# A change to a kernel

A Trainium2 kernel in raw Bass. Each change is traced through the code before it is run; then its result is given, and at the end why.

## The inputs

From the reference program:

~~~python
kernel_name = 'mk_seq_postln_d1_jaxref_r4_1a40e1'
_drawn_inputs = setup_inputs
def setup_inputs(seed: int=0):
    np.random.seed(seed)
    _w = jnp.asarray
    def _L0_attn_setup():
        import jax, jax.numpy as jnp
        import numpy as np
        import math
        B, N, E, D = (4, 2048, 256, 64)
        key = jax.random.key(seed)
        kx, kq, kk, kv, ko = jax.random.split(key, 5)
        x = jax.random.normal(kx, (B, N, E), dtype=jnp.float32)
        wq = jnp.sign(jax.random.normal(kq, (D, E), dtype=jnp.float32)) / math.sqrt(E)
        wk = jnp.sign(jax.random.normal(kk, (D, E), dtype=jnp.float32)) / math.sqrt(E)
        wv = jnp.sign(jax.random.normal(kv, (D, E), dtype=jnp.float32)) / math.sqrt(E)
        wo = jnp.sign(jax.random.normal(ko, (E, D), dtype=jnp.float32)) / math.sqrt(D)
        return {'x': x, 'wq': wq, 'wk': wk, 'wv': wv, 'wo': wo}
    _L0_attn_in = _L0_attn_setup()
    def _L0_ffn_setup():
        import jax, jax.numpy as jnp
        import numpy as np
        D_IN, D_HID = (256, 1024)
        def _ternary(key, shape):
            return jax.random.randint(key, shape, -1, 2).astype(jnp.float32)
        def _tlin(x, w, s):
            return jnp.einsum('bsi,oi->bso', x, w) * s
        key = jax.random.key(seed)
        ks = jax.random.split(key, 12)
        inv = lambda fan: 1.0 / np.sqrt(fan).astype(np.float32)
        return {'x': jax.random.normal(ks[0], (4, 512, D_IN), dtype=jnp.float32), 'w1_w': _ternary(ks[1], (D_HID, D_IN)), 'w1_s': jax.random.uniform(ks[2], (D_HID,), dtype=jnp.float32) * inv(D_IN), 'w2_w': _ternary(ks[3], (D_HID, D_IN)), 'w2_s': jax.random.uniform(ks[4], (D_HID,), dtype=jnp.float32) * inv(D_IN), 'h1_w': _ternary(ks[5], (D_HID, D_HID)), 'h1_s': jax.random.uniform(ks[6], (D_HID,), dtype=jnp.float32) * inv(D_HID), 'h2_w': _ternary(ks[7], (D_HID, D_HID)), 'h2_s': jax.random.uniform(ks[8], (D_HID,), dtype=jnp.float32) * inv(D_HID), 'w3_w': _ternary(ks[9], (D_IN, D_HID)), 'w3_s': jax.random.uniform(ks[10], (D_IN,), dtype=jnp.float32) * inv(D_HID)}
    _L0_ffn_in = _L0_ffn_setup()
    _d = {'L0_attn_x': _L0_attn_in['x'], 'L0_attn_wq': _L0_attn_in['wq'], 'L0_attn_wk': _L0_attn_in['wk'], 'L0_attn_wv': _L0_attn_in['wv'], 'L0_attn_wo': _L0_attn_in['wo'], 'L0_ffn_w1_w': _L0_ffn_in['w1_w'], 'L0_ffn_w1_s': _L0_ffn_in['w1_s'], 'L0_ffn_w2_w': _L0_ffn_in['w2_w'], 'L0_ffn_w2_s': _L0_ffn_in['w2_s'], 'L0_ffn_h1_w': _L0_ffn_in['h1_w'], 'L0_ffn_h1_s': _L0_ffn_in['h1_s'], 'L0_ffn_h2_w': _L0_ffn_in['h2_w'], 'L0_ffn_h2_s': _L0_ffn_in['h2_s'], 'L0_ffn_w3_w': _L0_ffn_in['w3_w'], 'L0_ffn_w3_s': _L0_ffn_in['w3_s']}
    _x0 = _d['L0_attn_x']
    _d['L0_attn_x'] = jax.random.normal(jax.random.fold_in(jax.random.key(seed), 1), (1, 4096, 256), dtype=_x0.dtype)
    del _x0
    return _d
def setup_inputs(seed=0):
    import zlib
    import numpy as np
    out = dict(_drawn_inputs(seed))
    spreads = {}
    factors = {'L0_ffn_w1_w': 8.0,
     'L0_ffn_w1_s': 8.0,
     'L0_ffn_w2_w': 8.0,
     'L0_ffn_w2_s': 8.0,
     'L0_ffn_h1_w': 8.0,
     'L0_ffn_h1_s': 8.0,
     'L0_ffn_h2_w': 8.0,
     'L0_ffn_h2_s': 8.0,
     'L0_ffn_w3_w': 8.0,
     'L0_ffn_w3_s': 8.0}
    for name, (base, spread) in spreads.items():
        noise = np.random.default_rng([zlib.crc32(name.encode()), seed]).standard_normal(out[name].shape)
        drawn = base * np.exp(spread * noise) if base else spread * noise
        out[name] = jnp.asarray(drawn.astype(out[name].dtype))
    for name, factor in factors.items():
        out[name] = (out[name] * factor).astype(out[name].dtype)
    return out
~~~

## The kernel

This version passes the check below. Parts that the changes do not touch are left out, as marked.

~~~python
import math
import concourse.bass as bass
from concourse import mybir
from contextlib import ExitStack
P = 128
TOK, E, D, HID = 4096, 256, 64, 1024
BLK = 512
NB = TOK // BLK
NP = NB // 2
TPB = BLK // P
EC = E // P
HC = HID // P
HALF = HID // 2
KH = HC // 2
EPS = 1e-5
CTX_SCALE = math.sqrt(3.0 / D)
NCST = 2
WCH = 1024
W1_AT, W2_AT = 0, EC * HID
NPROD = 7
USES = 18
SLOTS = 3
NU = 2 * KH
BITS = 3 * KH
BIT_ORDER = [("wkv", 0), ("wq", 0), ("whole", 0), ("w12", 0), ("w12", 1), ("whole", 1), ("sums", 0), ("whole", 2), ("whole", 3),
             ("whole", 4), ("sums", 1), ("sums", 2), ("sums", 3), ("whole", 5), ("sums", 4),
             ("whole", 6), ("whole", 7), ("sums", 5), ("sums", 6), ("sums", 7), ("w3", 0), ("w3", 1)]
def n_bits(what, i):
    upto = BIT_ORDER.index((what, i)) + 1
    return sum(2 if kind == "sums" else 1 for kind, _ in BIT_ORDER[:upto])
WARM_START = 7
TR1_AFTER = 4
ACT_TILES = (1, 3)
KV_ACT = (5, 6)
FLAGS = 7
Q_BANK = (4, 5, 6, 7, 4, 6, 7, 4)
KV_BANK = (0, 1, 3, 0, 1, 3, 0, 1)
def quarters(p):
    return (0, 1, 2, 3, 4, 5) if p % 2 == 0 else (1, 0, 3, 2, 5, 4)
def homes(p, l):
    a, b, c, d, e, f = quarters(p)
    return (a, b, c, d, e, f) if l == 0 else (f, e, b, a, c, d)
def slot_of(p, u):
    return (u - 2 if p == NP - 1 and u >= 16 else u) % SLOTS
def operand_home(p, u):
    if u < 2 * NPROD:
        x11, x21, x12, x22, t2, _ = homes(p, u // NPROD)
        return (x11, x21, t2, x11, x21, x12, x22)[u % NPROD]
    x11, x21, _, _, t2, c11 = homes(p, 1)
    return (c11, t2, x11, x21)[u - 2 * NPROD]
def build(nc, xT_in, xr_in, wkv_src, wq_in, wo_in, w1_in, w2_in, h1_in, h2_in, w3_src, sc_in, s3_in, out):
    f32, f32r, i32, u16 = mybir.dt.float32, mybir.dt.float32r, mybir.dt.int32, mybir.dt.uint16
    ALU, ACT, AX = mybir.AluOpType, mybir.ActivationFunctionType, mybir.AxisListType
    ctx = ExitStack()
    with ctx:
        def sem(name):
            return ctx.enter_context(nc.semaphore(name))
        width = {f32: 4, f32r: 4, i32: 4, mybir.dt.bfloat16: 2, mybir.dt.uint8: 1}
        first = -(-nc.sbuf_base // 32) * 32
        top = [first]
        def sb(name, shape, dt=f32):
            at = top[0]
            top[0] = at + -(-math.prod(shape[1:]) * width[dt] // 32) * 32
            assert top[0] <= nc.sbuf_usable_end
            return nc.alloc_sbuf_tensor_at(name, shape, dt, offset=at)
        def over(name, at, shape, dt=f32):
            return nc.alloc_sbuf_tensor_at(name, shape, dt, offset=at)
# ... lines 68 to 75 left out
        U = sb("U", [P, 2, KH, BLK])
        r_at = top[0]
        R = [sb(f"R{i}", [P, 2, KH, BLK], f32r) for i in range(SLOTS)]
# ... lines 79 to 107 left out
        ET = over("ET", q_at + 6144, [D, 2, D])
# ... lines 109 to 125 left out
        ps = ctx.enter_context(nc.psum_tensor("ps", [P, 8, BLK], f32))
        A, B = 0, 4
        q_dram = nc.dram_tensor("q_dram", (P, NB - 4, BLK), f32, kind="Internal").ap()
        w3_dram = nc.dram_tensor("w3_dram", (P, HC * E), f32, kind="Internal").ap()
        combos = nc.dram_tensor("combos", (P, 2, NPROD, KH, HALF), f32, kind="Internal").ap()
# ... lines 131 to 146 left out
        flagsum, fsum_done, flag_done = sem("flagsum"), sem("fsum_done"), sem("flag_done")
# ... lines 148 to 154 left out
        trhi_done, trlo_done = sem("trhi_done"), sem("trlo_done")
# ... lines 156 to 165 left out
        norm_done = [sem(f"norm_done{i}") for i in range(2)]
# ... lines 167 to 176 left out
        def n_prod(L, n, j):
            return 4 * (NPROD * L + n) + j + 1
        def n_xlo(f):
            return (1, NB)[f] if f < 2 else f
        def n_split(p, u, c):
            return KH * (USES * p + u) + c + 1
        def n_t(L, i):
            return 16 * L + i + 1
        def t_of(n, c):
            return {2: 2 * c + 1, 3: 8 + c, 4: 12 + c, 5: 2 * c}[n]
        def n_copy(L, i, j):
            return 12 * L + 4 * i + j + 1
        def n_add(L, i, j):
            return 12 * L + 4 * i + j + 1
        def n_gelu(L, i, j):
            return 16 * L + 4 * i + j + 1
        Q_HERE = 32
        def xf_rows(b):
            return 16 if b < 4 else 48
        UNIT_STORED = 32
        def rows_bank(b):
            if b < NB - 2:
                return A + 2 * (b % 2)
            return B + 2 * (b % 2)
        def rows_of(b):
            at = rows_bank(b)
            return ps[:, at:at + 2, :].rearrange("p a n -> p (a n)").rearrange("p (t e) -> p t e", e=E)
        def tail_rows(q):
            return ps[:, (B + 2, B + 3, A, A + 1)[q], 0:E]
        def tiles_of(x):
            return x.rearrange("p (t c n) -> p c t n", c=EC, t=TPB)
        def low_halves(ap):
            return ap.bitcast(u16).rearrange("p (n two) -> p n two", two=2)[:, :, 0]
        def flag_at(s):
            bank = (A + 3, B, B + 3, A + 3, B + 3, A + 3, B)[s]
            return ps[0:1, bank, 0:(2, 2, KH, 2 * KH, KH, 2 * KH, 4 * BITS)[s]]
        block = ctx.enter_context(nc.Block())
        @block.sync
        def _(sp):
            sources = (h1_in, h2_in)
            def load_xT(f):
                sp.dma_start(xT[f][:, :], xT_in[:, f * TPB * E:(f + 1) * TPB * E]).then_inc(xT_here[f], 16)
            def store_q(b):
                sp.wait_ge(q_raw, b - 1)
                sp.dma_start(q_dram[:, b - 4, :], q_stage[b - 4][:, :]).then_inc(q_stored, 16)
            def load_q(b):
                sp.wait_ge(q_stored, 16 * (NB - 4))
                sp.dma_start(xr[:, b % 4, 0:BLK], q_dram[:, b - 4, :]).then_inc(xf_in[b % 4], 16)
            def load_rows(b):
                sp.dma_start(xr[:, b % 4, :], xr_in[:, b * TPB * E:(b + 1) * TPB * E]).then_inc(xf_in[b % 4], 16)
            def load_rows_late(b):
                sp.wait_ge(qlo_done, b + 1)
                if b == 2:
                    sp.wait_ge(unit_out[4], UNIT_STORED)
                    sp.wait_ge(bits_done, n_bits("sums", 4))
                load_rows(b)
            def stage_w12(i):
                at = i * EC * HID
                sp.dma_start(w12_stage[:, at:at + EC * HID], (w1_in, w2_in)[i]).then_inc(w12_staged[i], 16)
            def load_w12(i):
                at = i * EC * HID
                sp.wait_ge(w12_staged[i], 16)
                sp.dma_start(w12[:, at:at + EC * HID].bitcast(f32), w12_stage[:, at:at + EC * HID]).then_inc(w12_in[i], 16)
            def relay_hidden(l, h):
                src = sources[l].rearrange("p (h i n) -> p h i n", h=2, i=KH)[:, :, :, 0:HALF]
                sp.dma_start(combos[:, l, 5 + h, :, :], src[:, h, :, :]).then_inc(hidden_relayed[l][h], 16)
            def load_unit(i):
                if i >= 6:
                    sp.wait_ge(l1_tile, 2 * HC * (i - 5))
                if 3 <= i <= 4:
                    sp.wait_ge(w12_in[i - 3], 16)
                    sp.wait_ge(bits_done, n_bits("w12", i - 3))
                src = sources[i // KH].rearrange("p (h i n) -> p h i n", h=2, i=KH)[:, :, i % KH, :]
                sp.dma_start(unit[i][:, :, :].rearrange("p (h a) n -> p h (a n)", h=2), src).then_inc(unit_in[i], 16)
            def store_unit(i):
                sp.wait_ge(combos_made, i + 1)
                sp.dma_start(combos[:, i // KH, 0:4, i % KH, :], unit[i][:, :, :]).then_inc(unit_out[i], 16)
                sp.dma_start(combos[:, i // KH, 4, i % KH, :], beside[i][:, :]).then_inc(unit_out[i], 16)
            def load_ring(g):
                L, n = g // NPROD, g % NPROD
                if g >= SLOTS:
                    sp.wait_ge(prod, n_prod((g - SLOTS) // NPROD, (g - SLOTS) % NPROD, KH - 1))
                if L < 2 and n < 2:
                    sp.wait_ge(hidden_relayed[L][n], 16)
                if L < 2 and n == 2:
                    for i in range(L * KH, (L + 1) * KH):
                        sp.wait_ge(unit_out[i], UNIT_STORED)
                sp.dma_start(ring[:, g % SLOTS, :, :].bitcast(f32), combos[:, L % 2, combo_of[n], :, :]).then_inc(ring_in[g % SLOTS], 16)
            def store_block(b):
                if b == NB - 2:
                    sp.wait_ge(tail_norm, TPB)
                else:
                    sp.wait_ge(norm_done[1], b + 1)
                sp.dma_start(out[:, b * TPB * E:(b + 1) * TPB * E], xr[:, b % 4, :]).then_inc(stored[b % 2], 16)
            sp.dma_start(xT[0][:, 0:E], xT_in[:, 0:E]).then_inc(x_first, 16)
# ... lines 272 to 356 left out
        def _(pool):
            nc.gpsimd.memset(ident[:, :], 0.0).then_inc(made, 1)
            pool.wait_ge(made, 1)
            nc.gpsimd.affine_select(out=ident[:, :], in_=ident[:, :], compare_op=ALU.not_equal, fill=1.0, base=0,
                                    pattern=[[-1, P]], channel_multiplier=1).then_inc(made, 1)
# ... lines 362 to 365 left out
            nc.gpsimd.memset(lowf[:, :, :], 0.0).then_inc(made, 1)
            pool.wait_ge(made, 7)
            def combine_first(i):
                w11, w21, _, w22 = (unit[i][:, a, :] for a in range(4))
                pool.wait_ge(unit_in[i], 16)
                pool.wait_ge(bits_done, n_bits("whole", i))
                if i >= 6:
                    pool.wait_ge(h_made, 2 * HC)
                nc.gpsimd.tensor_tensor(beside[i][:, :], w11, w21, ALU.subtract).then_inc(combo_step, 1)
                pool.wait_ge(combo_step, 3 * i + 1)
                nc.gpsimd.tensor_tensor(w21, w21, w22, ALU.add).then_inc(combo_step, 1)
            def combine_second(i):
                w11, w21, w12_, _ = (unit[i][:, a, :] for a in range(4))
                pool.wait_ge(combo_step, 3 * i + 2)
                nc.gpsimd.tensor_tensor(w11, w21, w11, ALU.subtract).then_inc(combo_step, 1)
                pool.wait_ge(combo_step, 3 * i + 3)
                nc.gpsimd.tensor_tensor(w12_, w12_, w11, ALU.subtract).then_inc(combos_made, 1)
            def combine(i):
                combine_first(i)
                combine_second(i)
            def inverse_deviation(ln, n):
                k = (n - ln) % 2
                pool.wait_ge(aggr_done[ln], n)
                nc.gpsimd.tensor_tensor(ve[ln][:, k, :], mv[ln][:, k, :, 1], eps[:, :], ALU.add).then_inc(ve_done[ln], 1)
                pool.wait_ge(ve_done[ln], n)
                nc.gpsimd.tensor_tensor(rstd[ln][:, k, :], ve[ln][:, k, :], nhalf[:, :], ALU.pow).then_inc(rstd_done[ln], 1)
            def lo_of_last(c):
                p, u = NP - 1, 16
                r = R[slot_of(p, u)]
                pool.wait_ge(hi_done, n_split(p, u, c))
                nc.gpsimd.tensor_tensor(r[:, 1, c, :], quarter[operand_home(p, u)][:, c, :], r[:, 0, c, :].bitcast(f32),
                                        ALU.subtract).then_inc(lo_tail, 1)
            def shift_of_block():
                pool.wait_ge(tile_norm[0], ACT_TILES[0])
                nc.gpsimd.tensor_tensor(shift[:, 0, :], mv[1][:, 0, :, 0], nones[:, :], ALU.mult).then_inc(shift_half, 1)
                pool.wait_ge(shift_half, 1)
                pool.wait_ge(rstd_done[1], NB - 1)
                nc.gpsimd.tensor_tensor(shift[:, 0, :], shift[:, 0, :], rstd[1][:, 0, :], ALU.mult).then_inc(shift_done, 1)
            def shift_of_tile(ln, q):
                pool.wait_ge(tile_rstd[ln], q + 1)
                nc.gpsimd.tensor_scalar(shift[:, ln, q:q + 1], mv[ln][:, ln, q, 0:1], rstd[ln][:, ln, q:q + 1], -1.0,
                                        ALU.mult, ALU.mult).then_inc(shift_done, 1)
            def inverse_deviation_tilewise(ln):
                for q in range(TPB):
                    pool.wait_ge(tile_aggr[ln], q + 1)
                    nc.gpsimd.tensor_tensor(ve[ln][:, ln, q:q + 1], mv[ln][:, ln, q, 1:2], eps[:, 0:1], ALU.add).then_inc(tile_ve[ln], 1)
                    pool.wait_ge(tile_ve[ln], q + 1)
                    nc.gpsimd.tensor_tensor(rstd[ln][:, ln, q:q + 1], ve[ln][:, ln, q:q + 1], nhalf[:, 0:1], ALU.pow).then_inc(tile_rstd[ln], 1)
                    if q < ACT_TILES[ln]:
                        shift_of_tile(ln, q)
            def quarter_made(p, l, which, c):
                if l == 0:
                    pool.wait_ge(h_made, HC * (2 * p + which // 2) + KH * (which % 2) + c + 1)
                else:
                    pool.wait_ge(gelu_done, n_gelu(2 * p, (0, 1, 3, 2)[which], c))
            def differences(p, l):
                L = 2 * p + l
                x11, _, x12, x22, t2 = (quarter[i] for i in homes(p, l)[:5])
                for c in range(KH):
# ... lines 425 to 427 left out
                    quarter_made(p, l, 3, c)
                    pool.wait_ge(t_done, n_t(L, 2 * c))
                    if l == 1:
                        pool.wait_ge(lo_done, n_split(p, 5, c))
                    elif p > 0:
                        pool.wait_ge(lo_done, n_split(p - 1, 16, c))
                    else:
                        pool.wait_ge(unit_out[0], UNIT_STORED)
                        pool.wait_ge(bits_done, n_bits("sums", 0))
                    nc.gpsimd.tensor_tensor(t2[:, c, :], x22[:, c, :], x12[:, c, :], ALU.subtract).then_inc(t_done, 1)
            def further_differences(p, l):
                L, u0 = 2 * p + l, NPROD * l
                x11, x21, _, _, t2 = (quarter[i] for i in homes(p, l)[:5])
                for c in range(KH):
                    pool.wait_ge(lo_done, n_split(p, u0, c))
                    pool.wait_ge(t_done, n_t(L, 2 * c + 1))
                    nc.gpsimd.tensor_tensor(x11[:, c, :], t2[:, c, :], x11[:, c, :], ALU.subtract).then_inc(t_done, 1)
                for c in range(KH):
                    pool.wait_ge(lo_done, n_split(p, u0 + 1, c))
                    nc.gpsimd.tensor_tensor(x21[:, c, :], x21[:, c, :], t2[:, c, :], ALU.subtract).then_inc(t_done, 1)
            combine(0)
            inverse_deviation_tilewise(0)
            combine(1)
            inverse_deviation(0, 1)
            combine(2)
            combine(3)
            combine(4)
            for p in range(NP):
                differences(p, 0)
                if p > 0:
                    inverse_deviation(1, 2 * p)
                further_differences(p, 0)
                if p == 0:
                    for i in range(KH + 1, NU):
                        combine(i)
                differences(p, 1)
                if p < NP - 1:
                    inverse_deviation(0, 2 * p + 2)
                    inverse_deviation(0, 2 * p + 3)
                further_differences(p, 1)
                if p == NP - 1:
                    for c in range(KH):
                        lo_of_last(c)
                inverse_deviation(1, 2 * p + 1)
            shift_of_block()
            inverse_deviation_tilewise(1)
        @block.scalar
        def _(act):
            taken = [0]
            def bits(src, s, col):
                if taken[0]:
                    act.wait_ge(bits_done, taken[0])
                taken[0] += 1
                n = math.prod(src.shape[1:])
                dst = junk[:, 0:n] if len(src.shape) == 2 else junk[:, 0:n].rearrange("p (a n) -> p a n", a=src.shape[1])
                nc.scalar.activation(dst, src, ACT.Copy, accum_out=lowf[:, s, col:col + 1]).then_inc(bits_done, 1)
            def bits_of_wkv():
                bits(low_halves(wkv[:, :, :].rearrange("p c n -> p (c n)")), 0, BITS - 2)
            def copy_kv(f):
                act.wait_ge(kv_ready, f + 1)
                act.wait_ge(et_ready, f - 3)
                nc.scalar.copy(kv[f % 4][:, :], ps[:, KV_BANK[f], :]).then_inc(act_kv_out, 1)
            def copy_kvt(f):
                act.wait_ge(kvt_ready, f - 1)
                nc.scalar.copy(kvT[f % 2][:, :], ps[:, KV_BANK[f], :]).then_inc(kvt_out, 1)
            def bits_of_wq():
                bits(low_halves(wq[:, :, :].rearrange("p c n -> p (c n)")), 0, BITS - 1)
            def high_x(f):
                act.wait_ge(xT_here[f], 16)
                if f == 0:
                    act.wait_ge(x_first, 16)
                nc.scalar.copy(xhi[f].rearrange("p c (t n) -> p c t n", t=TPB), tiles_of(xT[f])).then_inc(xhi_done, 1)
            def bits_of_w12(i):
                act.wait_ge(w12_staged[i], 16)
                bits(low_halves(w12_stage[:, i * EC * HID:(i + 1) * EC * HID]), 0, i)
            def bits_of_whole(i):
                act.wait_ge(unit_in[i], 16)
                bits(unit[i][:, 0:3:2, :].bitcast(u16).rearrange("p a (n two) -> p a n two", two=2)[:, :, :, 0], 1 + i // KH, i % KH)
            def bits_of_sums(i, parts=range(2)):
                act.wait_ge(combos_made, i + 1)
                if 0 in parts:
                    bits(low_halves(unit[i][:, :, :].rearrange("p a n -> p (a n)")), 1 + i // KH, KH + 2 * (i % KH))
                if 1 in parts:
                    bits(low_halves(beside[i][:, :]), 1 + i // KH, KH + 2 * (i % KH) + 1)
            def bits_of_w3(h):
                act.wait_ge(w3_in, 16)
                bits(low_halves(w3[:, h * KH:(h + 1) * KH, :].rearrange("p k e -> p (k e)")), 3, h)
            def raw_q(b):
                act.wait_ge(q_ready, b + 1)
                nc.scalar.copy(xr[:, b, 0:BLK] if b < 4 else q_stage[b - 4][:, :], ps[:, Q_BANK[b], :]).then_inc(q_raw, 1)
# ... lines 518 to 529 left out
            def hi_of_transposed(b, bank):
                act.wait_ge(tr_ready, b + 1)
                if b in (2, 3):
                    act.wait_ge(unit_out[b + 4], UNIT_STORED)
                for c in range(EC):
                    nc.scalar.copy(x1T[b % 2][:, 0, c, :], ps[:, bank + c, :]).then_inc(trhi_done, 1)
            def normalise_tile(ln, b, q, n, done):
                y = xr[:, b % 4, q * E:(q + 1) * E]
                act.wait_ge(shift_done, n)
                nc.scalar.activation(y, y, ACT.Identity, bias=shift[:, b % 2, q:q + 1], scale=rstd[ln][:, b % 2, q:q + 1]).then_inc(done, 1)
            def silu(beta, j, base):
                act.wait_ge(l1_tile, 2 * HC * beta + 2 * j + 1)
                if beta > 0 or j >= 2:
                    act.wait_ge(h_made, HC * beta + j - 1)
                if beta == 2 and j == 0:
                    act.wait_ge(unit_out[6], UNIT_STORED)
                    act.wait_ge(unit_out[7], UNIT_STORED)
                nc.scalar.activation(sg[:, j % 2, :], ps[:, base + (2 * j) % 4, :], ACT.Silu, scale=sc[:, 0, j:j + 1]).then_inc(silu_done, 1)
            def slot_free(p, u):
                if p == NP - 1 and u >= 16:
# ... lines 550 to 564 left out
            def hi(p, u, c):
# ... lines 566 to 570 left out
                elif u < NPROD:
                    beta, at = {0: (2 * p, 0), 1: (2 * p, KH), 6: (2 * p + 1, KH)}[n]
                    act.wait_ge(h_made, HC * beta + at + c + 1)
                else:
                    act.wait_ge(gelu_done, n_gelu(2 * p, {0: 0, 1: 1, 6: 2}[n], c))
# ... lines 576 to 621 left out
            def hidden(p, l):
                L, u0 = 2 * p + l, NPROD * l
                more = p < NP - 1
                if L == 1:
                    bits_of_sums(7)
                for j in range(KH):
                    copy_out(L, 0, j)
                    hi(p, u0 + 2, j)
                if L == 0:
                    hi_of_q(2)
                    hi_of_q(3)
                    bits_of_whole(5)
                for j in range(KH):
                    gelu(p, l, 0, j)
                    hi(p, u0 + 3, j)
                for j in range(KH):
                    copy_out(L, 1, j)
                    hi(p, u0 + 4, j)
                    if L == 0 and 1 <= j <= 2:
                        bits_of_sums(4, range(j - 1, j))
                if L == 0:
                    bits_of_whole(6)
                for j in range(KH):
                    copy_out(L, 2, j)
                    hi(p, u0 + 5, j)
                    if L == 0 and j == 1:
                        bits_of_whole(7)
                if more:
                    for i in range(2):
                        if L == 0:
                            continue
                        if l == 0:
                            hi_of_q(2 * p + 2 + i)
                        else:
                            hi_of_transposed(2 * p + 2 + i, A + 2 * i)
                for j in range(KH):
                    gelu(p, l, 1, j)
                    hi(p, u0 + 6, j)
                if L == 0:
                    bits_of_sums(5)
                if L == 1:
                    for h in range(2):
                        bits_of_w3(h)
                for j in range(KH):
                    gelu(p, l, 2, j)
                    hi(p, u0 + 7, j)
                if l == 1 and not more:
                    for c in range(KH):
                        hi(p, u0 + 8, c)
                    for c in range(KH):
                        hi(p, u0 + 9, c)
                if L == 0:
                    bits_of_sums(6)
                for j in range(KH):
                    gelu(p, l, 3, j)
                    if l == 0:
                        hi(p, u0 + 8, j)
                    elif not more:
                        hi(p, u0 + 10, j)
# ... lines 681 to 759 left out
        def _(dve):
            def flag_out(s):
                dve.wait_ge(flagsum, s + 1)
                nc.vector.tensor_reduce(fsum[:, s:s + 1], flag_at(s), AX.X, ALU.max).then_inc(fsum_done, 1)
                dve.wait_ge(fsum_done, s + 1)
                nc.vector.tensor_scalar(flag[:, s:s + 1], fsum[:, s:s + 1], 0.0, None, ALU.is_gt).then_inc(flag_done, 1)
            def lo_of_q(b):
                lower = slice(D, 2 * D)
                raw = ps[lower, Q_BANK[b], :] if b < 2 else xr[lower, b % 4, 0:BLK]
                dve.wait_ge(qhi_done, b + 1)
                nc.vector.tensor_tensor(qs[b % 2][lower, :], raw, qs[b % 2][lower, :].bitcast(f32), ALU.subtract).then_inc(qlo_done, 1)
            def low_x(f):
                if f < 2:
                    dve.wait_ge(kv_ready, f + 1)
                dve.wait_ge(xhi_done, f + 1)
                nc.vector.tensor_tensor(tiles_of(xlo[f]), tiles_of(xT[f]), xhi[f].bitcast(f32).rearrange("p c (t n) -> p c t n", t=TPB),
                                        ALU.subtract).then_inc(xlo_done, 1)
            def lo_of_transposed(b, bank):
                for c in range(EC):
                    dve.wait_ge(trhi_done, b * EC + (c + 1))
                    nc.vector.tensor_tensor(x1T[b % 2][:, 1, c, :], ps[:, bank + c, :], x1T[b % 2][:, 0, c, :].bitcast(f32),
                                            ALU.subtract).then_inc(trlo_done, 1)
            def residual1(b, bank):
                dve.wait_ge(op_ready, b)
                dve.wait_ge(xf_in[b % 4], xf_rows(b))
                nc.vector.tensor_tensor(xr[:, b % 4, :], ps[:, bank:bank + 2, :].rearrange("p a n -> p (a n)"),
                                        xr[:, b % 4, :], ALU.add).then_inc(sum_done[0], 1)
            def residual2(b):
                if b == 0:
                    dve.wait_ge(s3_here, 16)
                if b % 2 == 0:
                    dve.wait_ge(w3a, b // 2 + 1)
                else:
                    dve.wait_ge(w3b, b // 2 + 1)
                nc.vector.tensor_tensor(scaled, rows_of(b), s3b[:, :].unsqueeze(1).broadcast_to([P, TPB, E]),
                                        ALU.mult).then_inc(w3_used, 1)
                dve.wait_ge(w3_used, b + 1)
                nc.vector.tensor_tensor(xr[:, b % 4, :], scaled.rearrange("p t e -> p (t e)"), xr[:, b % 4, :],
                                        ALU.add).then_inc(sum_done[1], 1)
            def stats(ln, b, n, tiles=range(TPB)):
                y = xr[:, b % 4, :].rearrange("p (t e) -> p t e", e=E)
                dve.wait_ge(sum_done[ln], n)
                if n > 2:
                    dve.wait_ge(norm_done[ln], n - 2)
                elif b == 2:
                    dve.wait_ge(tile_norm[0], ACT_TILES[0])
# ... lines 806 to 815 left out
            def normalise(ln, b, n):
                y = xr[:, b % 4, :].rearrange("p (t e) -> p t e", e=E)
                dve.wait_ge(rstd_done[ln], n)
                for q in range(TPB):
                    last = nc.vector.tensor_scalar(y[:, q, :], y[:, q, :], mv[ln][:, b % 2, q, 0:1], rstd[ln][:, b % 2, q:q + 1],
                                                   ALU.subtract, ALU.mult)
                last.then_inc(norm_done[ln], 1)
            def gate(p, beta, j, base):
                x11, x21, x12, x22 = homes(p, 0)[:4]
                dst = ((x11, x21), (x12, x22))[beta % 2][j // KH]
                dve.wait_ge(silu_done, HC * beta + j + 1)
                dve.wait_ge(l1_tile, 2 * HC * beta + 2 * j + 2)
                nc.vector.scalar_tensor_tensor(quarter[dst][:, j % KH, :], ps[:, base + (2 * j + 1) % 4, :], sc[:, 1, j:j + 1],
                                               sg[:, j % 2, :], ALU.mult, ALU.mult).then_inc(h_made, 1)
            def lo(p, u, c):
                r = R[slot_of(p, u)]
                dve.wait_ge(hi_done, n_split(p, u, c))
                nc.vector.tensor_tensor(r[:, 1, c, :], quarter[operand_home(p, u)][:, c, :], r[:, 0, c, :].bitcast(f32),
                                        ALU.subtract).then_inc(lo_done, 1)
            def both_parts(c):
                r, x = R[slot_of(0, 1)], quarter[operand_home(0, 1)]
                dve.wait_ge(hi_done, n_split(0, 0, KH - 1))
                dve.wait_ge(h_made, KH + c + 1)
                nc.vector.tensor_copy(r[:, 0, c, :], x[:, c, :]).then_inc(hi_done, 1)
                lo(0, 1, c)
            def add_first(L, j):
                dve.wait_ge(cp_done, n_copy(L, 0, j))
                dve.wait_ge(prod, n_prod(L, 1, j))
                nc.vector.tensor_tensor(U[:, 0, j, :], ps[:, A + j, :], U[:, 0, j, :], ALU.add).then_inc(add_done, 1)
            def add_fourth(L, j):
                dve.wait_ge(cp_done, n_copy(L, 2, j))
                dve.wait_ge(prod, n_prod(L, 5, j))
                nc.vector.tensor_tensor(U[:, 1, j, :], ps[:, A + j, :], U[:, 1, j, :], ALU.add).then_inc(add_done, 1)
            def add_third(L, j):
                dve.wait_ge(cp_done, n_copy(L, 1, j))
                dve.wait_ge(prod, n_prod(L, 6, j))
                nc.vector.tensor_tensor(U[:, 0, j, :], ps[:, A + j, :], U[:, 0, j, :], ALU.add).then_inc(add_done, 1)
# ... lines 853 to 919 left out
                else:
                    for j in range(KH):
                        add_third(L, j)
                        if j < 2:
                            stats(1, NB - 2, NB - 1, (range(2), range(2, TPB))[j])
                        if j == 2:
                            lo(p, u0 + 10, 0)
                    for j in range(1, KH):
                        lo(p, u0 + 10, j)
                if l == 0 and more:
                    stats(0, a, a)
                    stats(0, b, b)
            nc.vector.memset(zeros[:, :], 0.0).then_inc(zeros_made, 1)
            def copy_kv(f):
                dve.wait_ge(kv_ready, f + 1)
                if f >= 4:
                    dve.wait_ge(et_ready, f - 3)
                nc.vector.tensor_copy(kv[f % 4][:, :], ps[:, KV_BANK[f], :]).then_inc(kv_out, 1)
            copy_kv(0)
            low_x(0)
            flag_out(0)
            copy_kv(1)
            for f in range(2, 5):
                low_x(f)
            for f in range(5, NB):
                low_x(f)
                copy_kv(f - 3)
            lo_of_q(0)
            low_x(1)
            copy_kv(7)
            dve.wait_ge(et_ready, NB)
            nc.vector.tensor_copy(ET[:, :, :], ps[0:D, 2, 0:D].unsqueeze(1).broadcast_to([D, 2, D])).then_inc(et_out, 1)
            dve.wait_ge(t1_ready, 1)
            dve.wait_ge(t1_hi, 1)
            nc.vector.scalar_tensor_tensor(T1s[:, 1, :], ps[:, 3, 0:E], CTX_SCALE, T1s[:, 0, :].bitcast(f32),
                                           ALU.mult, ALU.subtract).then_inc(t1_lo, 1)
            flag_out(1)
            def normalised_tilewise(ln, b, add):
                y = xr[:, b % 4, :].rearrange("p (t e) -> p t e", e=E)
                for q in range(TPB):
                    add(q, y[:, q, :]).then_inc(tile_sum[ln], 1)
                    dve.wait_ge(tile_sum[ln], q + 1)
                    nc.vector.bn_stats(st[ln][:, ln, q, :], y[:, q, :]).then_inc(tile_stats[ln], 1)
                    dve.wait_ge(tile_stats[ln], q + 1)
                    nc.vector.bn_aggr(mv[ln][:, ln, q, :], st[ln][:, ln, q, :]).then_inc(tile_aggr[ln], 1)
                for q in range(ACT_TILES[ln], TPB):
                    dve.wait_ge(tile_rstd[ln], q + 1)
                    nc.vector.tensor_scalar(y[:, q, :], y[:, q, :], mv[ln][:, ln, q, 0:1], rstd[ln][:, ln, q:q + 1],
                                            ALU.subtract, ALU.mult).then_inc(last_norm[ln], 1)
            def attention_residual(q, y):
                dve.wait_ge(op_tile, q + 1)
                return nc.vector.tensor_tensor(y, ps[:, q, 0:E], y, ALU.add)
            def down_residual(q, y):
                dve.wait_ge(w3b, NP - 1 + q + 1)
                nc.vector.tensor_tensor(scaled[:, q, :], tail_rows(q), s3b[:, :], ALU.mult).then_inc(tile_scaled, 1)
                dve.wait_ge(tile_scaled, q + 1)
                return nc.vector.tensor_tensor(y, scaled[:, q, :], y, ALU.add)
# ... lines 977 to 1023 left out
        def _(pe):
            def q_pieces(pieces, view):
                for n in pieces:
                    b, part, c = n // 4, n // 2 % 2, n % 2
                    if part == 0 and c == 0:
                        pe.wait_ge(xhi_done, b + 1)
                        if b >= 4:
                            pe.wait_ge(*((fsum_done, 2), (q_raw, 1), (q_raw, 2), (q_raw, 3))[b - 4])
                    if part == 1 and c == 0:
                        pe.wait_ge(xlo_done, n_xlo(b))
# ... lines 1034 to 1051 left out
            def kv_copied(f):
                if f in KV_ACT:
                    return (act_kv_out, KV_ACT.index(f) + 1)
                return (kv_out, f + 1 - sum(i < f for i in KV_ACT))
            def kv_transposed(f, view):
                if f >= 3:
                    pe.wait_ge(*kv_copied(f - 3))
                for part in range(2):
                    pe.wait_ge(*((xhi_done, f + 1) if part == 0 else (xlo_done, n_xlo(f))))
                    for c in range(EC):
                        x = xhi[f][:, c, :] if part == 0 else tiles_of(xlo[f])[:, c, :, :]
                        last = nc.tensor.matmul(ps[:, KV_BANK[f], :], wkvr[:, c, :] if view is exact else wkv[:, c, :], view(x),
                                                start=part == 0 and c == 0, stop=part == 1 and c == 1)
                last.then_inc(kvt_ready, 1)
            def kv_turned(f):
                pe.wait_ge(kvt_out, f - 1)
                for q in range(TPB):
                    last = nc.tensor.transpose(ps[:, KV_BANK[f], q * P:(q + 1) * P], kvT[f % 2][:, q * P:(q + 1) * P], ident[:, :])
                last.then_inc(kv_ready, 1)
            def energy(f):
                pe.wait_ge(*kv_copied(f))
                for q in range(TPB):
                    k, v = kv[f % 4][:, q * P:q * P + D], kv[f % 4][:, q * P + D:(q + 1) * P]
                    last = nc.tensor.matmul(ps[0:D, 2, 0:D], v, k, start=(f == 0 and q == 0),
                                            stop=(f == NB - 1 and q == TPB - 1))
                last.then_inc(et_ready, 1)
            def keep_clock(n, bank):
                for _ in range(n):
                    nc.tensor.matmul(ps[:, bank, :], zeros[:, 0:P], zeros[:, :], start=True, stop=True)
            def attention_tile(b, q, to):
                for part in range(2):
                    if b == 0 and q == 0:
                        pe.wait_ge((t1_hi, t1_lo)[part], 1)
                    last = nc.tensor.matmul(to, qs[b % 2][:, q * P:(q + 1) * P], T1s[:, part, :], start=part == 0, stop=part == 1)
                return last
            def attention_out(b, to):
                pe.wait_ge(qlo_done, b + 1)
                for q in range(TPB):
                    last = attention_tile(b, q, to(q))
                last.then_inc(op_ready, 1)
            def transposed_tile(b, q, bank):
                y = xr[:, b % 4, :].rearrange("p (t e) -> p t e", e=E)
                for c in range(EC):
                    last = nc.tensor.transpose(ps[:, bank + c, q * P:(q + 1) * P], y[:, q, c * P:(c + 1) * P], ident[:, :])
                return last
            def transposes(b, bank):
                pe.wait_ge(norm_done[0], b)
                for q in range(TPB):
                    last = transposed_tile(b, q, bank)
                last.then_inc(tr_ready, 1)
            def flag_sum(s):
                pe.wait_ge(bits_done, n_bits(*(("wq", 0), ("w12", 1), ("whole", KH - 1), ("sums", KH - 1), ("whole", NU - 1),
                                               ("sums", NU - 1), ("w3", 1))[s]))
                if s < FLAGS - 1:
                    row, col, n = ((0, BITS - 2, 2), (0, 0, 2), (1, 0, KH), (1, KH, 2 * KH), (2, 0, KH), (2, KH, 2 * KH))[s]
                    at = lowf[:, row, col:col + n]
                else:
                    at = lowf[:, :, :].rearrange("p s c -> p (s c)")
                nc.tensor.matmul(flag_at(s), ones[:, :], at, start=True, stop=True).then_inc(flagsum, 1)
            inexact = [None] * FLAGS
            def load_flag(s):
                pe.wait_ge(flag_done, s + 1)
                inexact[s] = pe.value_load(flag[0:1, s:s + 1], min_val=0, max_val=1)
            def exact(ap):
                return ap
            def plain(ap):
                return ap.bitcast(f32)
            def stages_from(s, stages):
                if s == len(stages):
                    return
                load_flag(s)
                with pe.If(inexact[s] == 0):
                    stages[s](exact)
                    stages_from(s + 1, stages)
                with pe.Else():
                    for n in range(s, len(stages)):
                        pe.wait_ge(flag_done, n + 1)
                        stages[n](plain)
            def l1_free(beta, t):
                p = beta // 2
                if t >= 4:
                    u = t - 4
                    pe.wait_ge(silu_done if u % 2 == 0 else h_made, HC * beta + u // 2 + 1)
                elif beta % 2 == 1:
                    pe.wait_ge(silu_done if t % 2 == 0 else h_made, HC * (beta - 1) + HC - 1 + t // 2)
                elif beta > 0:
                    pe.wait_ge(gelu_done, n_gelu(2 * p - 1, 1, t))
            def l1(beta, base, view, side=None):
                for t in range(2 * HC):
                    j, at = t // 2, (W1_AT, W2_AT)[t % 2]
                    l1_free(beta, t)
                    if beta == 0 and t < 2:
                        pe.wait_ge(w12_in[t % 2], 16)
                    for n in range(2 * EC):
                        c, part = (n % EC, n // EC) if t == 0 else (n // 2, n % 2)
                        if t == 0:
                            pe.wait_ge((trhi_done, trlo_done)[part], beta * EC + (c + 1))
                        w = view(w12[:, at + c * HID + j * P:at + c * HID + (j + 1) * P])
                        last = nc.tensor.matmul(ps[:, base + t % 4, :], w, view(x1T[beta % 2][:, part, c, :]),
                                                start=n == 0, stop=n == 2 * EC - 1)
                    last.then_inc(l1_tile, 1)
                    if side is not None:
                        side(t)
            def bank_free(p, l, n, j):
                L = 2 * p + l
                if n == 0 and l == 0:
                    if j == 0 and p == 0:
                        pe.wait_ge(sum_done[0], 1)
                        pe.wait_ge(trlo_done, 2 * EC)
                    elif j == 0:
                        pe.wait_ge(h_made, 2 * HC * (p + 1))
                elif n == 0:
                    pe.wait_ge(gelu_done, n_gelu(L - 1, 1, j))
# ... lines 1165 to 1180 left out
                else:
                    pe.wait_ge(add_done, n_add(L, 1, j))
            def product(p, l, n, view, side=None):
                L, u = 2 * p + l, NPROD * l + n
                g = NPROD * L + n
                bank = B if n in (0, 2, 3, 4) else A
                for j in range(KH):
# ... lines 1188 to 1193 left out
                    if L < 2 and n == 1 and j == KH - 1:
                        pe.wait_ge(fsum_done, 4 + 2 * L)
                    bank_free(p, l, n, j)
                    if j == 0:
# ... lines 1198 to 1209 left out
            def hidden(p, l, view):
                without_sums(p, l, view)
                with_sums(p, l, view)
            def without_sums(p, l, view):
                product(p, l, 0, view)
                product(p, l, 1, view)
            def with_sums(p, l, view):
                L = 2 * p + l
                more = p < NP - 1
                a, b = 2 * p + 2, 2 * p + 3
                product(p, l, 2, view)
                product(p, l, 3, view)
                if more and l == 1:
                    for i in range(2):
                        pe.wait_ge(add_done, n_add(L, 0, 2 * i + 1))
                        transposes(a + i, A + 2 * i)
                product(p, l, 4, view)
                def attention(i):
                    pe.wait_ge(gelu_done, n_gelu(L, 1, 2 * i + 1))
                    attention_out(a + i, lambda q, at=B + 2 * i: ps[:, at + q // 2, q % 2 * E:(q % 2 + 1) * E])
                def first_side(j):
                    if j == 1:
                        pe.wait_ge(gelu_done, n_gelu(0, 1, KH - 1))
                        flag_sum(4)
                    if j >= 2:
                        if j == KH - 1:
                            pe.wait_ge(fsum_done, 5)
                        attention(j - 2)
                product(p, l, 5, view, first_side if L == 0 else None)
                if l == 0 and more and p > 0:
                    attention(0)
                    attention(1)
                if p == 0 and l == 1:
                    pe.wait_ge(gelu_done, n_gelu(L, 1, 0))
                    flag_sum(6)
                if not more and l == 1:
                    w3_half(NB - 2, 0, view)
                    w3_half(NB - 2, 1, view)
                product(p, l, 6, view)
            def w3_half(b, half, view):
                p, u = b // 2, 14 + 2 * (b % 2) + half
                at = {14: 0, 15: KH, 16: KH, 17: 0}[u]
                first = u in (14, 16)
                slot = R[slot_of(p, u)]
                if first and b < NB - 2:
                    for j in range(2 * (b % 2), 2 * (b % 2) + 2):
                        pe.wait_ge(add_done, n_add(2 * p + 1, 2, j))
                elif first:
                    for j in range(2 * (b % 2), 2 * (b % 2) + 2):
                        pe.wait_ge(gelu_done, n_gelu(2 * p + 1, 1, j))
                for k in range(KH):
                    pe.wait_ge(lo_done, n_split(p, u, k))
                    w = view(w3[:, at + k, :])
                    for q in range(TPB):
                        for part in range(2):
                            last = nc.tensor.matmul(rows_of(b)[:, q, :], view(slot[:, part, k, q * P:(q + 1) * P]), w,
                                                    start=first and k == 0 and part == 0 and q % 2 == 0,
                                                    stop=not first and k == KH - 1 and part == 1, skip_group_check=True)
                if u == 15:
                    last.then_inc(w3a, 1)
                if u == 16:
                    last.then_inc(w3c, 1)
                if u == 17:
                    last.then_inc(w3b, 1)
            def w3_last(view):
                p, L = NP - 1, 2 * NP - 1
                def tile(u, q, chunks=range(KH)):
                    first = u == 16
                    slot, at = R[slot_of(p, u)], KH if first else 0
                    if first and 0 in chunks:
                        pe.wait_ge(*((gelu_done, n_gelu(L, 1, 2 + q)) if q < 2 else (add_done, n_add(L, 2, q - 2))))
                    for k in chunks:
                        if q == 0:
                            pe.wait_ge(*((lo_tail, k + 1) if first else (lo_done, n_split(p, 16, k))))
                        for part in range(2):
                            last = nc.tensor.matmul(tail_rows(q), view(slot[:, part, k, q * P:(q + 1) * P]), view(w3[:, at + k, :]),
                                                    start=first and k == 0 and part == 0, stop=not first and k == KH - 1 and part == 1,
                                                    skip_group_check=True)
                    if not first and KH - 1 in chunks:
                        last.then_inc(w3b, 1)
                tile(16, 0)
                tile(16, 1)
                tile(17, 0, range(3))
                tile(16, 2, range(2))
                tile(17, 0, range(3, KH))
                tile(16, 2, range(2, KH))
                tile(17, 1)
                tile(16, 3)
                tile(17, 2)
                tile(17, 3)
            pe.wait_ge(zeros_made, 1)
            keep_clock(WARM_START, 3)
            pe.wait_ge(wkv_in, 16)
            kv_products(0)
            pe.wait_ge(made, 7)
            flag_sum(0)
            kv_products(1)
            energy(0)
            def front(view):
                pe.wait_ge(wq_rounded, 1)
                pe.wait_ge(wkv_rounded, 1)
                q_pieces(range(4), view)
                energy(1)
                kv_transposed(2, view)
                kv_transposed(3, view)
                kv_turned(2)
                kv_transposed(4, view)
                kv_turned(3)
                q_pieces(range(4, 6), view)
                energy(2)
                for f in range(5, NB):
                    kv_transposed(f, view)
                    kv_turned(f - 1)
# ... lines 1323 to 1329 left out
                pe.wait_ge(et_out, 1)
                pe.wait_ge(fsum_done, 1)
                nc.tensor.matmul(ps[:, 3, 0:E], ET[:, :, :].rearrange("p a d -> p (a d)"), wo[:, :],
                                 start=True, stop=True).then_inc(t1_ready, 1)
# ... lines 1334 to 1339 left out
            def transposed_first(q):
                pe.wait_ge(*((tile_norm[0], q + 1) if q < ACT_TILES[0] else (last_norm[0], q - ACT_TILES[0] + 1)))
                return transposed_tile(0, q, 6)
            def attention_half(h):
                pe.wait_ge(qlo_done, 2)
                if h == 0:
                    pe.wait_ge(q_raw, NB - 2)
                for q in (2 * h, 2 * h + 1):
                    last = attention_tile(1, q, ps[:, 4 + h, q % 2 * E:(q % 2 + 1) * E])
                return last
            def first_l1(view):
                def side(t):
                    if t == 2 * TR1_AFTER + 1:
                        pe.wait_ge(trlo_done, EC)
                        transposes(1, 6)
                def flag_side(t):
                    if t == HC:
                        pe.wait_ge(trlo_done, 2 * EC)
                        flag_sum(2)
                pe.wait_ge(q_raw, 5)
                for q in range(TPB):
                    last = transposed_first(q)
                last.then_inc(tr_ready, 1)
                attention_half(0)
                attention_half(1).then_inc(op_ready, 1)
                l1(0, A, view, side)
                l1(1, A, view, flag_side)
            stages_from(0, (front, first_l1, lambda view: without_sums(0, 0, view), lambda view: with_sums(0, 0, view),
                            lambda view: without_sums(0, 1, view), lambda view: with_sums(0, 1, view)))
            load_flag(FLAGS - 1)
            def rest(view):
                for p in range(NP):
                    if p > 0:
                        hidden(p, 0, view)
                        hidden(p, 1, view)
                    if p < NP - 1:
                        l1(2 * p + 2, B, view)
                        w3_half(2 * p, 0, view)
                        w3_half(2 * p, 1, view)
                        w3_half(2 * p + 1, 0, view)
                        l1(2 * p + 3, B, view)
                        w3_half(2 * p + 1, 1, view)
                    else:
                        w3_last(view)
            with pe.If(inexact[FLAGS - 1] == 0):
                rest(exact)
            with pe.Else():
                rest(plain)
def kernel(**inputs):
    import numpy as np
    import concourse.bacc as bacc
    from concourse.bass_utils import run_bass_kernel_spmd
    def get(name):
        return np.asarray(inputs["L0_" + name])
    x = get("attn_x").reshape(P, NB, TPB, E)
    arrays = {
        "xT": x.reshape(P, NB, TPB, EC, P).transpose(4, 1, 2, 3, 0).reshape(P, TOK * EC),
        "x_rows": x.reshape(P, NB * TPB * E),
        "wkv": np.concatenate([get("attn_wk"), get("attn_wv")], 0).T.reshape(EC, P, 2 * D).transpose(1, 0, 2),
        "wqT": np.concatenate([get("attn_wq")] * 2, 0).T.reshape(EC, P, 2 * D).transpose(1, 0, 2),
        "woT": get("attn_wo").T,
# ... lines 1401 to 1410 left out
    args = [nc.dram_tensor("in_" + n, a.shape, mybir.dt.from_np(a.dtype), kind="ExternalInput").ap() for n, a in arrays.items()]
    out = nc.dram_tensor("out", (P, NB * TPB * E), mybir.dt.float32, kind="ExternalOutput").ap()
# ... lines 1413 to 1416 left out
~~~

## The check

Each version is built for the chip and then run in the instruction-level simulator with its race detector on. The run must end, and the outputs must be finite and agree with the reference within bounds. A version can fail by a data race, a semaphore race, a deadlock, NaN or inf, wrong values, a read of memory that it has not written, or a refusal by the build. The simulator fills memory that was never written with NaN and refuses most reads of bytes that still belong to an earlier tile. The race detector takes semaphore waits and drains, with what follows from them, as order. Queue order serves between TensorE's matmuls and transposes, except in the row-tile case below; on another engine it does not order a compute instruction's write after an earlier compute instruction's read, whatever the distance. It also counts as data races, when nothing orders them, two engines on one PSUM bank and 32-partition quadrant, reads included; two matmuls from different row tiles of one tiling mode into one bank and quadrant; and two Pool instructions in which different Q7 cores both read or both write the same 16 partitions, the cores being counted from each operand's start partition. A wait on an engine's compute instruction covers its earlier compute instructions. Most reads of SBUF or PSUM bytes last written under another tensor's name are refused, padding included.

## Change 1, to the kernel above

~~~diff
--- before.py
+++ after.py
@@ -33,6 +33,7 @@
 ACT_TILES = (1, 3)
 KV_ACT = (5, 6)
 FLAGS = 7
+TILES_AHEAD = 4
 Q_BANK = (4, 5, 6, 7, 4, 6, 7, 4)
 KV_BANK = (0, 1, 3, 0, 1, 3, 0, 1)
 def quarters(p):
@@ -449,6 +450,7 @@
             inverse_deviation_tilewise(0)
             combine(1)
             inverse_deviation(0, 1)
+            pool.wait_ge(norm_done[0], 1)
             combine(2)
             combine(3)
             combine(4)
@@ -941,9 +943,12 @@
             copy_kv(1)
             for f in range(2, 5):
                 low_x(f)
-            for f in range(5, NB):
-                low_x(f)
-                copy_kv(f - 3)
+            copy_kv(2)
+            low_x(5)
+            copy_kv(3)
+            low_x(6)
+            low_x(7)
+            copy_kv(4)
             lo_of_q(0)
             low_x(1)
             copy_kv(7)
@@ -1136,8 +1141,8 @@
                     pe.wait_ge(silu_done if t % 2 == 0 else h_made, HC * (beta - 1) + HC - 1 + t // 2)
                 elif beta > 0:
                     pe.wait_ge(gelu_done, n_gelu(2 * p - 1, 1, t))
-            def l1(beta, base, view, side=None):
-                for t in range(2 * HC):
+            def l1(beta, base, view, side=None, tiles=range(2 * HC)):
+                for t in tiles:
                     j, at = t // 2, (W1_AT, W2_AT)[t % 2]
                     l1_free(beta, t)
                     if beta == 0 and t < 2:
@@ -1294,8 +1299,8 @@
                 tile(17, 0, range(3, KH))
                 tile(16, 2, range(2, KH))
                 tile(17, 1)
+                tile(17, 2)
                 tile(16, 3)
-                tile(17, 2)
                 tile(17, 3)
             pe.wait_ge(zeros_made, 1)
             keep_clock(WARM_START, 3)
@@ -1364,8 +1369,11 @@
                 attention_half(1).then_inc(op_ready, 1)
                 l1(0, A, view, side)
                 l1(1, A, view, flag_side)
+            def first_pairs_end(view):
+                with_sums(0, 1, view)
+                l1(2, B, view, None, range(TILES_AHEAD))
             stages_from(0, (front, first_l1, lambda view: without_sums(0, 0, view), lambda view: with_sums(0, 0, view),
-                            lambda view: without_sums(0, 1, view), lambda view: with_sums(0, 1, view)))
+                            lambda view: without_sums(0, 1, view), first_pairs_end))
             load_flag(FLAGS - 1)
             def rest(view):
                 for p in range(NP):
@@ -1373,7 +1381,7 @@
                         hidden(p, 0, view)
                         hidden(p, 1, view)
                     if p < NP - 1:
-                        l1(2 * p + 2, B, view)
+                        l1(2 * p + 2, B, view, None, range(TILES_AHEAD if p == 0 else 0, 2 * HC))
                         w3_half(2 * p, 0, view)
                         w3_half(2 * p, 1, view)
                         w3_half(2 * p + 1, 0, view)
~~~

### Trace

1. Hunks, in order.
   - A constant `TILES_AHEAD = 4` is added.
   - Pool gains a wait on `norm_done[0]` between `inverse_deviation(0, 1)` and `combine(2)`.
   - The DVE front is reordered: `copy_kv(2)`, `low_x(5)`, `copy_kv(3)`, `low_x(6)`, `low_x(7)`, `copy_kv(4)`. This touches `kv_out`, `xlo_done` and PSUM banks 3, 0, 1.
   - `l1` gets a `tiles` argument.
   - In `w3_last`, `tile(17, 2)` moves before `tile(16, 3)`. This touches banks A and A+1 and `w3b`.
   - A new `first_pairs_end` runs `l1(2, B, ...)` tiles 0 to 3 after `with_sums(0, 1)`, in banks 4 to 7.
   - `rest` starts `l1(2)` at tile 4 when p is 0.

2. Pool wait: can `norm_done[0]` reach 1 without `combine(2)`? `normalise(0, b, 1)` waits on `rstd_done[0]` at 1. That increment comes from `inverse_deviation(0, 1)`, issued just before the new wait. PE needs the same normalisation for `transposes(1, 6)` after l1 tile 2*4+1 = 9. `BIT_ORDER` puts whole 2, 3, 4 and sums 1 before sums 2, and of these only sums 2 needs `combos_made` at 3. `combine(0)` and `combine(1)` have already finished, so sums 0 and 1 are available. The DVE and ACT placement around it is left out. No printed line closes a cycle.

3. DVE front, first trip. `copy_kv(2)` needs `kv_ready` at 3, from `kv_turned(2)`. PE reaches it through `kv_transposed(2)` (`n_xlo(2)` = 2) and `kv_transposed(3)` (`n_xlo(3)` = 3, `kv_out` 1). DVE has issued `low_x` for 0, 2, 3, 4, so `xlo_done` reaches 4. `energy(1)` needs `kv_out` 2, which `copy_kv(1)` gives. The turn also needs `kvt_out` 1, an ACT copy that waits on `kvt_ready` 1. The printed waits are met.

4. Middle and last trips. `copy_kv(3)` needs `kv_ready` 4. `kv_turned(3)` follows `kv_transposed(4)`, which needs `xlo_done` 4 and `kv_out` 2. `copy_kv(4)` needs `kv_ready` 5 and `et_ready` 1. `kv_turned(4)` follows `energy(2)` with `kv_out` 3 and `kv_transposed(5)` with `xlo_done` 5. Both are ahead of it on DVE. The low order 0, 2, 3, 4, 5, 6, 7, 1 and the copy order 0, 1, 2, 3, 4, 7 are unchanged, so `n_xlo` and `kv_copied` still name the right increments.

5. Does an earlier copy lose protection? `kv_out` 3 formerly implied `low_x(5)`, and 4 implied `low_x(6)`. The PE readers `kv_transposed(5)` and `(6)` wait for `xlo_done` 5 and 6 themselves. That closes the printed uses.

6. Tail order. `tile(16, 2)` has finished issuing all its chunks before `tile(17, 2)`, and both write bank A. `tile(16, 3)` starts bank A+1 after `add_done` at `n_add(L, 2, 1)`. The bit clear from its start therefore cannot touch bank A: the Trainium skill's PSUM page limits the clear to the one 2 KiB bank. `w3b` is still incremented for q = 0, 1, 2, 3 in order, which is what `down_residual` expects. The low parts of unit 17 were all awaited at q = 0.

7. `l1` counts. Early tiles are 0 to 3 and `rest` runs 4 to 15. All 16 increments of `l1_tile` come once and in order, starting from 2 * 16 = 32. Tile 0 selects `x1T[0]` and waits for `trhi_done`/`trlo_done` at 5 and 6. Tile 4 waits for `silu_done` at 8 * 2 + 1 = 17, produced from tile 0 without PE help. The view is already exact or plain for w12 after `flag_sum(1)`. No count is lost.

8. Who else uses banks 4 to 7 when tiles 0 to 3 write? `l1_free(2, t)` for t < 4 waits on `gelu_done` at `n_gelu(1, 1, t)` = 21 + t. That frees the B banks from product 4 of L = 1. Does it also cover the flag sums? `flag_at(6)` takes bank `(A + 3, B, B + 3, A + 3, B + 3, A + 3, B)[6]`, which is B, bank 4. `with_sums(0, 1)` runs `flag_sum(6)` after `gelu_done` 21, writing partition 0 of bank 4, columns 0 to 4 * 12 - 1 = 47. DVE reads that row in `flag_out(6)` after `flagsum` 7.

9. Before the change, the next PE write into bank 4 was l1 tile 0 in `rest`, behind `load_flag(FLAGS - 1)`. That call waits for `flag_done` at 7, which follows the DVE read. Now PE runs `flag_sum(6)`, product 6 in bank A, then tile 0 into `ps[:, 4, :]`, and only then `load_flag(6)`. The other flag reads have guards too: `fsum_done` 4 and 6 in `product`, 5 in `first_side`, 2 in `q_pieces`, for flag 0 the wait of `load_flag(0)` for `flag_done` 1 ahead of `front`, and for flag 2 the wait of `load_flag(2)` for `flag_done` 3 ahead of `without_sums(0, 0)`. No printed line waits for `fsum_done` 7 ahead of tile 0.

10. Could another wait imply the read?
    - `gelu_done` 21 precedes `flag_sum(6)` itself, so it cannot.
    - `trlo_done` 5 and 6 belong to block 2, transposed after product 3 into A and A+1. Product 5 reuses those banks before `flag_sum(6)`, so these point to earlier work too.
    - Product 6 waits for `add_done` at `n_add(1, 1, j)` = 17 + j, which are `add_fourth` results of product 5, plus presumably the low parts of unit 13, its operand. ACT issues `hi(0, 13, j)` before `bits_of_w3`, and `flag_sum(6)` waits for those bits, so those splits need nothing from the flag.
    - Only a DVE order with `flag_out(6)` ahead of `add_fourth(1, 3)` or the last low part of unit 13 would cover the read. That part of DVE's `hidden` is left out, as are parts of `product`.

11. If DVE takes the flag after those adds, a TensorE write and a VectorE read meet in bank 4, quadrant 0, unordered. The Trainium skill's PSUM page says any such pair of engines on one bank and quadrant collides. PE queue order does not hold back DVE, and the 32 matmuls of product 6 give time but no semaphore order, which the detector needs.

12. Forecast. The reordered copies, the tail swap and the tile counts close. The Pool wait has no printed cycle. The outstanding fault is l1 tile 0 of block 2 overtaking the last flag's read in bank 4, because the guard `flag_done` 7 now comes after it. It depends on an unprinted DVE position, but each printed wait traces to work independent of that read. A data race is the likeliest outcome.

Verdict before the run: it fails with a data race (chance of passing: 27 in 100).

### Result

The version failed with a data race.

~~~text
PsumBankConflict: PSUM bank conflict (core 0): PE WRITE(ps) and the earlier DVE READ(ps) both use PSUM bank 4, partitions 0-31, and nothing orders them: the earlier instruction is DVE instruction #196 and engine PE is only synchronized with DVE instructions through #193.
Prior Instruction I-3386 : DVE TensorReduce wait:S[flagsum]>=7 out=[dt.float32@fsum_88_set+6:[[7, 1], [1, 1]]] in=[dt.float32@ps_set+2048:[[4096, 1], [1, 48]]] op=AluOpType.max axis=AxisListType.X  update:S[fsum_done]++1
Current Instruction I-5597 :  PE Matmult wait:S[trhi_done]>=5 out=[dt.float32@ps_set+2048:[[4096, 128], [1, 512]]] in=[dt.float32r@x1T0_63_set:[[2048, 128], [1, 512]], dt.float32r@w12_49_set:[[4096, 128], [1, 128]]] start_tensor_calc=True stop_tensor_calc=False tile_size=(128, 128) tile_position=(0, 0) 
~~~

## Trying a fix

Steps 8 to 11 found this fault. DVE #196, waiting for `flagsum` 7, is `flag_out(6)`'s read of 48 columns in bank 4; the PE write waiting for `trhi_done` 5 is `l1(2)` tile 0, ordered only through DVE #193. It needs `fsum_done` 7 first.

~~~diff
--- before.py
+++ after.py
@@ -1372,4 +1372,5 @@
             def first_pairs_end(view):
                 with_sums(0, 1, view)
+                pe.wait_ge(fsum_done, FLAGS)
                 l1(2, B, view, None, range(TILES_AHEAD))
             stages_from(0, (front, first_l1, lambda view: without_sums(0, 0, view), lambda view: with_sums(0, 0, view),
~~~

`fsum_done` 7 is raised by the seventh flag reduction itself, so every early tile follows that PSUM read. The wait closes no new cycle: the original PE waited for `flag_done` 7 at this same point, before any tile of `l1(2)`, and `flag_sum(6)` is already issued. No count changes and both views take the wait. The remaining risk is a later fault in the tail swap that the first report hid. Chance of passing: 91 in 100.

The patched version passed the check.

It was not run on a chip. The patch cures the fault, because PE now waits for the reduction that reads the row. It gives up only a start of the early tiles before that read; the compare behind `flag_done` 7 and the register load may still overlap the early tiles. No other printed place needs mending. The front, Pool and tail hunks were never run alone, so none is proven singly.

## Why change 1 failed

The deciding rule comes from the PSUM page of the Trainium skill and from the check: two engines on one bank and quadrant need an order. Before the change `load_flag(FLAGS - 1)` gave it, ahead of `rest`. A chip is exposed too. If the accesses overlap, the page gives PSUM_COLLISION and wrong read data; a tile 0 finishing first would overwrite the row the flag is taken from.

The trace in hindsight. Steps 8 and 9 decided it and hold. Recounted: `n_gelu(1, 1, t)` is 21 + t, `n_add(1, 1, j)` is 17 + j, and the flag row has 4 * 12 = 48 columns. Steps 10 and 11 rested on the unprinted part of DVE's `hidden`; the message settles that doubt against the change. The doubts on the Pool wait, DVE front, tail swap and tile counts stand closed for this check, since the patched version keeps all of them. No second fault was named.

To carry over. When matmuls are moved ahead of a flag or register load, list what that load's wait also protected: here every PSUM bank the moved matmuls write needs its last reader on another engine ordered before them, small flag reductions included.
